# A change to a kernel

A Trainium2 kernel in raw Bass. Each change is traced through the code before it is run; then its result is given, and at the end why.

## The inputs

The reference program's inputs, by name, type and shape:

~~~text
L0_attn_x: float32 [16, 512, 128]
L0_attn_Wq: float32 [1024, 128]
L0_attn_Wk: float32 [256, 128]
L0_attn_Wv: float32 [256, 128]
L0_attn_Wo: float32 [128, 1024]
L0_attn_qA: float32 [8, 128]
L0_attn_qB: float32 [1024, 8]
L0_attn_kA: float32 [8, 128]
L0_attn_kB: float32 [256, 8]
L0_attn_vA: float32 [8, 128]
L0_attn_vB: float32 [256, 8]
L0_attn_oA: float32 [8, 1024]
L0_attn_oB: float32 [128, 8]
L0_ffn_router_w: float32 [128, 64]
L0_ffn_router_b: float32 [64]
L0_ffn_w1: float32 [64, 128, 32]
L0_ffn_b1: float32 [64, 32]
L0_ffn_w2: float32 [64, 32, 128]
L0_ffn_b2: float32 [64, 128]
L0_ffn_sw1: float32 [2, 128, 256]
L0_ffn_sb1: float32 [2, 256]
L0_ffn_sw2: float32 [2, 256, 128]
L0_ffn_sb2: float32 [2, 128]
~~~

## The kernel

This version passes the check below. Parts that the changes do not touch are left out, as marked.

~~~python
from contextlib import ExitStack
import concourse.bass as bass
from concourse import mybir
F32 = mybir.dt.float32
F32R = mybir.dt.float32r
ALU = mybir.AluOpType
ACT = mybir.ActivationFunctionType
AX_X = mybir.AxisListType.X
P = 128
NQ, NKV, HD, RANK = 16, 4, 64, 8
HALF = HD // 2
NE, EH, TOPK = 64, 32, 8
# ... lines 13 to 15 left out
QK_SCALE = HD ** -0.5
class Batch:
    def __init__(self, const, reg=None):
        self.const, self.reg = const, reg
        self.parity = const % 2
    def plus(self, n):
        return Batch(self.const + n, self.reg)
    def index(self):
        return self.const if self.reg is None else self.reg * 2 + self.const
    def nth(self, per_batch, k):
        base = self.const * per_batch + k
# ... lines 27 to 35 stand in the diff
    GP = PAIRS // NKV
    PERIODS = PAIRS * TT // 2
    AHEAD = 5
    ALL = NB * PERIODS
    QKV = (NQ + 2 * NKV) * HD
    OCH = QKV // P
    PROJ = TT * (QKV // 512)
    EC = NE * EH // P
    EPC = P // EH
    SC = ES * HS // P
# ... lines 46 to 51 stand in the diff
    def sb(name, shape, dt=F32):
        return ctx.enter_context(nc.sbuf_tensor(name, shape, dt))
    def psum(name):
        return ctx.enter_context(nc.psum_tensor(name, [P, 512], F32))
    def sem(name):
        return ctx.enter_context(nc.semaphore(name))
# ... lines 58 to 60 left out
    k_pair = [sb("k_pair0", [P, NKV, 2, S], F32R)]
    q_block = [None, None, None]
    q_block[2] = sb("q_block2", [P, 2, 4, S], F32R)
    q_block[0] = sb("q_block0", [P, 2, 4, S], F32R)
    at_block1 = next_tensor()
    q_block[1] = sb("q_block1", [P, 2, 4, S], F32R)
    k_pair.append(sb("k_pair1", [P, NKV, 2, S], F32R))
    at_probs = next_tensor()
    probs = sb("probs", [P, 4, 2, S])
# ... lines 70 to 73 left out
    xt_hi = sb("xt_hi", [P, S], F32R)
    xt_lo = sb("xt_lo", [P, S], F32R)
# ... lines 76 to 78 left out
    v_sb = [sb("v_sb0", [P, TT, NKV * HD])]
    x_in = sb("x_in", [P, TT, D])
    x_norm = sb("x_norm", [P, TT, D])
    v_sb.append(sb("v_sb1", [P, TT, NKV * HD]))
    probs_sum = sb("probs_sum", [P, 2, 2, S])
    O_RING = PAIRS + 2
    o_t = sb("o_t", [P, O_RING, S])
    wo_hi = sb("wo_hi", [P, PAIRS, D], F32R)
    wo_lo = sb("wo_lo", [P, PAIRS, D], F32R)
    o_hi = sb("o_hi", [P, 2, S], F32R)
    o_lo = sb("o_lo", [P, 2, S], F32R)
# ... lines 90 to 104 stand in the diff
    stats = sb("stats", [P, 4, TT, 6])
    mean_var = sb("mean_var", [P, 4, TT, 2])
    rstd = sb("rstd", [P, 4, TT])
    minus_half = sb("minus_half", [P, TT])
    eps = sb("eps", [P, TT])
    def over(start, *tensors):
        placed = []
        for name, shape, dt in tensors:
            placed.append(nc.alloc_sbuf_tensor_at(name, shape, dt, offset=start))
            size = 4
            for n in shape[1:]:
                size *= n
            start += size
        return placed
    w1_hi, w1_lo, w2_hi, w2_lo, spread = over(
# ... lines 120 to 124 left out
        ("spread", [P, EC * P], F32R))
    hidden, gated, gated_hi, gated_lo = over(
        at_block1,
        ("hidden", [P, HIDDEN, S], F32),
        ("gated", [P, GATED, S], F32),
        ("gated_hi", [P, SPLITS, S], F32R),
        ("gated_lo", [P, SPLITS, S], F32R))
# ... lines 132 to 135 left out
    xe_t, xe_hi0, xe_hi1, xe_lo0, xe_lo1, weight_t0 = over(
# ... lines 137 to 140 left out
        ("xe_lo0", [P, S], F32R),
        ("xe_lo1", [P, S], F32R),
        ("weight_t0", [P, S], F32R))
    weight_t1, weight_split, logits, expo, chosen, weights, ye_t, xe_again = over(
        at_work,
        ("weight_t1", [P, S], F32R),
# ... lines 147 to 151 left out
        ("ye_t", [P, S], F32),
        ("xe_again", [P, TT, D], F32))
    out_sb, = over(at_v0, ("out_sb", [P, TT, D], F32))
# ... lines 155 to 164 left out
    small = sb("small", [P, 5, TT])
    w_raw, b_raw, wo_raw = over(
        at_probs,
# ... lines 168 to 177 stand in the diff
    lora_a = o_flat[:, 1792:1792 + 3 * P].rearrange("p (o d) -> p o d", o=3)
    oa_raw = o_flat[:, 2304:2304 + 1024]
    wo_fold = o_t[:, 0:2, :]
    ps_pair = [ctx.enter_context(nc.psum_tensor(f"ps_pair{i}", [P, 2, 512], F32)) for i in range(2)]
    ps_out = psum("ps_out")
    ps_prep = psum("ps_prep")
    ps_post = psum("ps_post")
    ps_sum = psum("ps_sum")
    half_bank = [ps_pair[i // 2][:, i % 2, :] for i in range(4)]
    ps_hidden = half_bank[0:2]
    ps_weight = half_bank[2:4] + [ps_sum[:]]
    ps_y = [ps_out, ps_post]
    ident_loaded = sem("ident_loaded")
    const_loaded = sem("const_loaded")
# ... lines 192 to 196 left out
    set_dve = sem("set_dve")
# ... lines 198 to 216 left out
    post_chain = sem("post_chain")
    xt_hi_done = sem("xt_hi_done")
    roped = sem("roped")
# ... lines 220 to 230 stand in the diff
    projected = sem("projected")
    y_copied = sem("y_copied")
    post_stat = sem("post_stat")
    post_rstd = sem("post_rstd")
    x_again_loaded = sem("x_again_loaded")
    post_dve = sem("post_dve")
# ... lines 237 to 243 left out
    set_act2 = sem("set_act2")
    set_dve2 = sem("set_dve2")
# ... lines 246 to 288 left out
    for c in range(1, NB):
        first = (c - 1) * PERIODS
        prep_jobs[first - 1, 3] = ("x", c, 0)
        for n in range(PROJ):
            prep_jobs[first + PROJ_AT[n], 1] = ("proj", c, n)
            prep_jobs[first + TURN_AT[n][0], TURN_AT[n][1]] = ("turn", c, n)
    prep_order = sorted(prep_jobs)
    assert len(prep_order) == ALL // 4 - 1 + (NB - 1) * (1 + 2 * PROJ)
    counted = [(0,) + job for job in first_jobs] + [(c, kind, n) for kind, c, n in (prep_jobs[at] for at in prep_order) if kind != "max"]
# ... lines 298 to 300 left out
    def job_at(t, side):
        return prep_jobs.get((t, side), (None, 0, 0))
    def prep_bank(c, job):
        if c == 0 and job[0] == "proj":
            return half_bank[job[1] % 3]
        if c == 0 and job[0] == "turn":
# ... lines 307 to 322 stand in the diff
                 "logits": -2, "shift": -1, "exp": 0, "top": 2, "match": 3, "pick": 4, "weigh": 5,
                 "turn_weights": 8, "copy": 9}
    ROUTER_FIRST = {"rstd": 0, "stats": 0, "norm0": 1, "norm1": 1, "norm2": 1, "norm3": 2, "turn": 3, "split": 4,
# ... lines 326 to 335 left out
    x1_tiles = x1_dram.rearrange("b (t p) d -> p (b t) d", p=P)
    out_tiles = out.rearrange("b (t p) d -> p (b t) d", p=P)
    block = ctx.enter_context(nc.Block())
    def slots(slot):
        for n in range(NB):
            slot(Batch(n), left=NB - 1 - n, first=n == 0)
    def routed(b, c, stage):
        at = ROUTER_AT[stage]
        if b.const == 0 and c == ROUTER_FIRST[stage]:
            return Batch(1)
        if at < 0 and c == at + CHUNKS and b.const + 2 < NB:
            return b.plus(2)
        if at >= 0 and c == at and b.const > 0 and b.const + 1 < NB:
            return b.plus(1)
        return None
    def chunk(b, c):
        return b.const * CHUNKS + c
# ... lines 353 to 355 left out
    def _(sp):
        sp.dma_start(ident[:], ident_d).then_inc(ident_loaded, 16)
        sp.dma_start(x_in[:], x_tiles[:, 0:TT, :]).then_inc(x_loaded, 16)
        sp.dma_start(b_raw[:, 0:8, :], qB.rearrange("(o p) r -> p o r", p=P)).then_inc(b_loaded, 16)
        sp.dma_start(b_raw[:, 8:10, :], kB.rearrange("(o p) r -> p o r", p=P)).then_inc(b_loaded, 16)
        sp.dma_start(b_raw[:, 10:12, :], vB.rearrange("(o p) r -> p o r", p=P)).then_inc(b_loaded, 16)
# ... lines 362 to 371 stand in the diff
        sp.dma_start(bias_rows[EC:CHUNKS, :], sb1.rearrange("e (c h) -> (e c) h", h=P)).then_inc(loaded_small, 16)
        sp.dma_start(bias_rows[CHUNKS:CHUNKS + ES, :], sb2).then_inc(loaded_small, 16)
        sp.dma_start(b2_sb[0:NE, :], b2).then_inc(loaded_small, 16)
        sp.dma_start(b2_sb[NE:2 * NE, :], b2).then_inc(loaded_small, 16)
# ... lines 376 to 380 left out
            sp.dma_start(x1_tiles[:, bass.ds(a.index() * TT, TT), :], x1).then_inc(x1_stored, 16)
        def load_x_again(a):
# ... lines 383 to 388 stand in the diff
        def load_again(a):
            if a.has(1, 0):
# ... lines 391 to 395 left out
        def load_experts():
            sp.wait_ge(stacked, PROJ * NB)
            sp.dma_start(w1_sb[:, 0:EC * P].rearrange("d (e h) -> d e h", e=NE), w1.rearrange("e d h -> d e h")).then_inc(loaded_w1, 16)
            sp.dma_start(w1_sb[:, EC * P:CHUNKS * P].rearrange("d (e h) -> d e h", e=ES), sw1.rearrange("e d h -> d e h")).then_inc(loaded_w1, 16)
            sp.dma_start(w2_sb[:, 0:EC * D].rearrange("p (c d) -> p c d", d=D), w2.rearrange("(c e) h d -> (e h) c d", e=EPC)).then_inc(loaded_w2, 16)
            sp.dma_start(w2_sb[:, EC * D:CHUNKS * D].rearrange("p (c d) -> p c d", d=D), sw2.rearrange("e (c h) d -> h (e c) d", h=P)).then_inc(loaded_w2, 16)
        def load_spread():
            sp.wait_ge(pv_done, ALL - PERIODS)
            sp.dma_start(spread_raw[:], spread_d).then_inc(loaded_spread, 16)
        def load_first_x1():
            sp.wait_ge(x1_stored, 16)
            sp.wait_ge(set_dve2, 4 + 2 * PIECES)
            sp.dma_start(x_in[:], x1_tiles[:, 0:TT, :]).then_inc(xe_loaded, 16)
        def slot(b, left=0, first=False):
            if left >= 2:
                load_x(b.plus(2))
            if not left:
                load_experts()
# ... lines 414 to 419 stand in the diff
            if left >= 2:
                load_x1(b.plus(2))
            if not first:
                load_again(b.plus(-1))
                store(b.plus(-1))
# ... lines 425 to 430 stand in the diff
        sp.wait_ge(x1_stored, 16 * NB)
        sp.wait_ge(set_dve2, SET_DVE)
# ... lines 433 to 437 left out
    def _(pool):
# ... lines 439 to 441 left out
        def rstd_of(which, b, stat, done, chain, chain_value):
            pool.wait_ge(stat, b.nth(1, 1))
            nc.gpsimd.tensor_tensor(rstd[:, which, :], mean_var[:, which, :, 1], eps[:], ALU.add).then_inc(chain, 1)
            pool.wait_ge(chain, chain_value)
            nc.gpsimd.tensor_tensor(rstd[:, which, :], rstd[:, which, :], minus_half[:], ALU.pow).then_inc(done, 1)
        def rotate(c, n):
            pool.wait_ge(roped, c * PROJ + n + 1)
            if tile_and_columns(n)[1] < 2:
# ... lines 450 to 452 left out
                nc.gpsimd.tensor_tensor(c4[:, :, 1, :], c4[:, :, 1, :], s4[:, :, 0, :], ALU.add).then_inc(rope_sum, 1)
# ... lines 454 to 456 left out
            part = [[products[:, a, :, e, :].unsqueeze(2).to_broadcast([P, NKV, 2, HALF]) for e in range(2)] for a in range(2)]
            nc.gpsimd.tensor_tensor(twice[:, :, :, 0, :], part[0][0], part[1][1], ALU.subtract)
            nc.gpsimd.tensor_tensor(twice[:, :, :, 1, :], part[0][1], part[1][0], ALU.add).then_inc(rope_sum, 1)
        def add_probs(t):
# ... lines 461 to 466 left out
            if t % 2 == 0:
                nc.gpsimd.tensor_tensor(total, probs[:, at, :, :], probs[:, at + 1, :, :], ALU.add).then_inc(add_done, 1)
            else:
                pool.wait_ge(exp_done, 2 * t + 1)
                pool.wait_ge(add_done, t)
                nc.gpsimd.tensor_tensor(total, total, probs[:, at, :, :], ALU.add).then_inc(half_added, 1)
                pool.wait_ge(exp_done, 2 * t + 2)
                pool.wait_ge(half_added, t // 2 + 1)
                nc.gpsimd.tensor_tensor(total, total, probs[:, at + 1, :, :], ALU.add).then_inc(add_done, 1)
# ... lines 476 to 489 left out
        def slot(b):
            for r in range(PERIODS):
# ... lines 492 to 501 left out
                kind, c, n = job_at(t, 1)
                if kind == "proj":
                    rotate(c, n)
        def experts_slot(b, left=0, first=False):
# ... lines 506 to 522 left out
        for pair in range(PAIRS):
# ... lines 524 to 530 left out
    def _(act):
        def x_hi(c):
            act.wait_ge(prep_pe, prepared(c, ("x", 0)))
            nc.scalar.activation(xt_hi[:], ps_prep[:], ACT.Copy).then_inc(xt_hi_done, 1)
        def stack_hi(c, n):
# ... lines 536 to 538 left out
            bank = prep_bank(c, ("turn", n))
            if col < 2:
# ... lines 541 to 543 left out
                nc.scalar.activation(q_block[(2 * c + col) % 3][:, 0, :, cols], bank.rearrange("p (h t) -> p h t", h=4),
                                     ACT.Copy).then_inc(stacked_hi, 1)
# ... lines 546 to 548 left out
            nc.scalar.activation(k_pair[c % 2][:, :, 0, cols], bank.rearrange("p (h t) -> p h t", h=NKV), ACT.Copy).then_inc(stacked_hi, 1)
# ... lines 550 to 556 left out
        def copy_max(g):
            act.wait_ge(max_turned, g + 1)
            nc.scalar.activation(max_rows[:, g % 2, :], ps_prep[:], ACT.Copy).then_inc(max_ready, 1)
        def copy_out(n):
            act.wait_ge(pv_done, 2 * n + 2)
# ... lines 562 to 570 stand in the diff
            if n >= 2:
                act.wait_ge(projected, n - 1)
            nc.scalar.activation(o_hi[:, n % 2, :], o_t[:, n % O_RING, :], ACT.Copy).then_inc(o_high, 1)
        def copy_y(a):
            act.wait_ge(projected, (a + 1) * PAIRS)
            if a > 0:
                act.wait_ge(x1_stored, 16 * a)
            nc.scalar.activation(y_t[:], ps_post[:], ACT.Copy).then_inc(y_copied, 1)
        def round_xe(c):
# ... lines 580 to 582 left out
            nc.scalar.activation(xe_hi[c.parity][:], ps_prep[:], ACT.Copy).then_inc(xe_rounded, 1)
        def activate(b, c):
            g = chunk(b, c)
            act.wait_ge(up_done, g + 1)
            if c < EC:
                if g >= HIDDEN:
                    act.wait_ge(weighted, routed_until(g - HIDDEN))
                dst = hidden[:, g % HIDDEN, :]
            else:
                act.wait_ge(gated_lo_done, g - GATED + 1)
                dst = gated[:, g % GATED, :]
            nc.scalar.activation(dst, ps_hidden[c % 2], ACT.Silu, bias=bias_cols[:, c:c + 1]).then_inc(activated, 1)
        def gate_hi(b, c):
# ... lines 596 to 602 left out
            nc.scalar.activation(gated_hi[:, g % SPLITS, :], gated[:, g % GATED, :], ACT.Copy).then_inc(gated_hi_done, 1)
# ... lines 604 to 606 left out
        def slot(b):
            last = b == NB - 1
            for r in range(PERIODS):
                t = b * PERIODS + r
                kind, c, n = job_at(t - 1, 3)
                if kind == "turn":
                    stack_hi(c, n)
                if kind == "x" and t > 0:
                    x_hi(c)
                if kind == "max":
# ... lines 617 to 621 left out
                kind, c, n = job_at(t, 2)
                if kind == "turn":
                    stack_hi(c, n)
                if last and r == A_BIAS:
                    act.wait_ge(set_pe2, 1)
                    nc.scalar.activation(bias_cols[:], ps_prep[:, 0:CHUNKS + ES], ACT.Copy).then_inc(set_act2, 1)
                if last and r == A_TURN:
# ... lines 629 to 636 stand in the diff
                    copy_out(t // 2 - 1)
        def experts_slot(b, left=0, first=False):
            for c in range(CHUNKS):
                if c + LEAD < CHUNKS:
                    activate(b, c + LEAD)
                elif left:
                    activate(b.plus(1), c + LEAD - CHUNKS)
                if c + LEAD - ROUND_LAG < CHUNKS:
                    gate_hi(b, c + LEAD - ROUND_LAG)
                elif left:
                    gate_hi(b.plus(1), c + LEAD - ROUND_LAG - CHUNKS)
# ... lines 648 to 662 left out
        nc.scalar.activation(lora_b[:, 0:4, :], half_bank[0][0:RANK, :], ACT.Copy, scale=LORA_SCALE)
        nc.scalar.activation(lora_b[:, 4:8, :], half_bank[1][0:RANK, :], ACT.Copy, scale=LORA_SCALE)
        nc.scalar.activation(lora_b[:, 8:12, :], half_bank[2][0:RANK, :], ACT.Copy, scale=LORA_SCALE)
        nc.scalar.activation(lora_b[:, 12, :], half_bank[3][0:RANK, 0:P], ACT.Copy, scale=LORA_SCALE).then_inc(set_act, 1)
        for n in range(3):
            act.wait_ge(set_pe, 2 + n)
            for c0, c1, is_v in ((0, 512, False),) if n < 2 else ((0, 256, False), (256, 512, True)):
                src, dst = half_bank[n][:, c0:c1], w_fold[:, n, c0:c1]
# ... lines 671 to 673 left out
                last = nc.scalar.activation(dst, src, ACT.Copy, scale=QK_SCALE if n < 2 else 1.0)
            last.then_inc(set_act, 1)
        for n in range(PROJ):
            if n == 1:
                act.wait_ge(set_pe, 5)
                nc.scalar.activation(wo_fold[:, 0, :], ps_out[:], ACT.Copy)
                nc.scalar.activation(wo_fold[:, 1, :], ps_post[:], ACT.Copy).then_inc(set_act, 1)
            stack_hi(0, n)
        copy_max(0)
# ... lines 683 to 697 stand in the diff
    @block.vector
    def _(dve):
        def variance(which, src, stat):
# ... lines 701 to 706 left out
        def normalise(which, out, src, t):
            return nc.vector.tensor_scalar(out[:, t, :], src[:, t, :], mean_var[:, which, t, 0:1], rstd[:, which, t:t + 1],
                                           ALU.subtract, ALU.mult)
# ... lines 710 to 722 left out
        def rope_products(c, n):
# ... lines 724 to 726 left out
            bank = prep_bank(c, ("proj", n))
# ... lines 728 to 730 left out
            nc.vector.tensor_tensor(rope_c[r][:, 0:width].rearrange("p (h i) -> p h i", i=HALF), src, cs, ALU.mult)
            if col == 2:
                if c >= 2:
                    dve.wait_ge(pv_done, (c - 1) * PERIODS)
                nc.vector.tensor_copy(v_sb[c % 2][:, tt, :], bank[:, width:512])
            dst = rope_s[r][:, 0:512] if col < 2 else rope_c[r][:, width:512]
            nc.vector.tensor_tensor(dst.rearrange("p (h i) -> p h i", i=HALF), src, sn,
                                    ALU.mult).then_inc(roped, 1)
        def stack_lo(c, n):
            tt, col = tile_and_columns(n)
            cols = slice(tt * P, tt * P + P)
            bank = prep_bank(c, ("turn", n))
            dve.wait_ge(stacked_hi, c * PROJ + n + 1)
            if col < 2:
                q = q_block[(2 * c + col) % 3]
                nc.vector.tensor_tensor(q[:, 1, :, cols], bank.rearrange("p (h t) -> p h t", h=4), q[:, 0, :, cols].bitcast(F32),
# ... lines 747 to 749 left out
            nc.vector.tensor_tensor(heads[:, :, 1, :], bank.rearrange("p (h t) -> p h t", h=NKV), heads[:, :, 0, :].bitcast(F32),
                                    ALU.subtract).then_inc(stacked, 1)
        def maxima(u):
            c, i = u // 2, u % 2
            group, pair, qt = c // 4, c % PERIODS // 2, 2 * (c % 2) + i
            dve.wait_ge(s_done, u + 1)
            if c % 4 == 0 and i == 0 and group >= 2:
                dve.wait_ge(max_turned, group - 1)
# ... lines 758 to 773 stand in the diff
        def y_norm(a):
            dve.wait_ge(post_rstd, a + 1)
            for t in range(TT):
                last = normalise(1, x1, ps_post[:].rearrange("p (t d) -> p t d", t=TT), t)
            last.then_inc(post_dve, 1)
        def residual(a):
            dve.wait_ge(post_dve, a + 1)
            dve.wait_ge(x_again_loaded, 16 * (a + 1))
            nc.vector.tensor_tensor(x1, x1, x_again[:], ALU.add).then_inc(x1_done, 1)
# ... lines 783 to 797 left out
        def per_token(k):
            return small[:, k, :].unsqueeze(2).to_broadcast([P, TT, NE])
        def shift_logits(c):
            dve.wait_ge(prep_pe2, c.nth(ROUTE_PE, 2))
            bias = router_bias[:].unsqueeze(1).to_broadcast([P, TT, NE])
            nc.vector.tensor_tensor(logits[:], ps_prep[:, 0:TT * NE].rearrange("p (t e) -> p t e", t=TT), bias, ALU.add).then_inc(route_dve, 1)
# ... lines 804 to 806 left out
            nc.vector.tensor_tensor(logits[:], logits[:], per_token(0), ALU.add).then_inc(route_dve, 1)
# ... lines 808 to 822 left out
        def weigh(c):
# ... lines 824 to 827 left out
            nc.vector.tensor_tensor(weight_split[:], weights[:].unsqueeze(2).to_broadcast(twice),
                                    small[:, 4, :].unsqueeze(2).unsqueeze(3).to_broadcast(twice), ALU.mult).then_inc(weight_ready, 1)
# ... lines 830 to 837 left out
        def weigh_hidden(b, c):
            g = chunk(b, c)
            dve.wait_ge(activated, g + 1)
            if g >= GATED:
                dve.wait_ge(gated_lo_done, g - GATED + 1)
            nc.vector.tensor_tensor(gated[:, g % GATED, :], hidden[:, g % HIDDEN, :], ps_weight[c % 3], ALU.mult).then_inc(weighted, 1)
        def copy_ye(b):
# ... lines 845 to 847 left out
            nc.vector.tensor_scalar(ye_t[:], ps_y[b.parity][:], sb2_sum[:, 0:1], None, ALU.add).then_inc(ye_copied, 1)
# ... lines 849 to 858 left out
        def ye_sum(a):
            dve.wait_ge(post_dve2, a.nth(1, 1))
            dve.wait_ge(xe_again_loaded, a.nth(16, 16))
            nc.vector.tensor_tensor(out_sb[:], out_sb[:], xe_again[:], ALU.add).then_inc(out_done, 1)
# ... lines 863 to 866 left out
        def split_weights(raw, hi, lo, loaded, piece, done_before):
# ... lines 868 to 870 left out
            nc.vector.tensor_copy(hi[:, cols], raw[:, cols]).then_inc(set_dve2, 1)
            dve.wait_ge(set_dve2, done_before + 2 * piece + 1)
            nc.vector.tensor_tensor(lo[:, cols], raw[:, cols], hi[:, cols].bitcast(F32), ALU.subtract).then_inc(set_dve2, 1)
        def ahead(r):
            if r == A_BIAS_SPLIT:
                dve.wait_ge(loaded_small, 7 * 16)
                dve.wait_ge(set_act2, 1)
                nc.vector.tensor_tensor(sb2_sum[:], bias_cols[:, CHUNKS:CHUNKS + 1], bias_cols[:, CHUNKS + 1:CHUNKS + 2], ALU.add).then_inc(set_dve2, 1)
                nc.vector.tensor_copy(b2_hi[:], b2_sb[:]).then_inc(set_dve2, 1)
                dve.wait_ge(set_dve2, 2)
                nc.vector.tensor_tensor(b2_lo[:], b2_sb[:], b2_hi[:].bitcast(F32), ALU.subtract).then_inc(set_dve2, 1)
            if A_W1_SPLIT <= r < A_W1_SPLIT + PIECES:
                split_weights(w1_sb, w1_hi, w1_lo, loaded_w1, r - A_W1_SPLIT, 3)
            if r == A_SPREAD_COPY:
                dve.wait_ge(loaded_spread, 16)
                dve.wait_ge(st_done, 2 * (ALL - PERIODS // 2))
                nc.vector.tensor_copy(spread[:], spread_raw[:]).then_inc(set_dve2, 1)
# ... lines 888 to 902 left out
                copy_weights(Batch(0))
        def slot(b):
# ... lines 905 to 912 stand in the diff
                if kind == "x" and t > 0:
                    x_lo(c)
                if r == Y_NORMED and b > 0:
# ... lines 916 to 923 stand in the diff
                if t + AHEAD < ALL:
                    maxima(2 * (t + AHEAD))
                    maxima(2 * (t + AHEAD) + 1)
                kind, c, n = job_at(t, 2)
                if kind == "turn":
# ... lines 929 to 936 stand in the diff
                    norm_x_out(b + 2)
                if r == Y_NORMED and b > 0:
                    y_norm(b - 1)
                    residual(b - 1)
                if last:
                    ahead(r)
        def experts_slot(b, left=0, first=False):
            for c in range(CHUNKS):
                if c + LEAD < EC:
                    weigh_hidden(b, c + LEAD)
                elif left and c + LEAD >= CHUNKS:
                    weigh_hidden(b.plus(1), c + LEAD - CHUNKS)
                if not first and c == Y_COPIED:
# ... lines 950 to 954 left out
                if not first and c == Y_STATS:
                    ye_stats(b.plus(-1))
                if not first and c == Y_NORM:
                    ye_norm(b.plus(-1))
                if not first and c == Y_SUM:
                    ye_sum(b.plus(-1))
        nc.vector.memset(neg_max[:], 0.0)
# ... lines 962 to 970 stand in the diff
            nc.vector.tensor_copy(wqkv_hi[:, cols], w_fold[:, n, :]).then_inc(set_dve, 1)
            dve.wait_ge(set_dve, 2 + 2 * n)
            nc.vector.tensor_tensor(wqkv_lo[:, cols], w_fold[:, n, :], wqkv_hi[:, cols].bitcast(F32), ALU.subtract).then_inc(set_dve, 1)
# ... lines 974 to 980 left out
        nc.vector.tensor_copy(wo_hi[:].rearrange("p (a c) d -> p a (c d)", a=2), wo_fold).then_inc(set_dve, 1)
        dve.wait_ge(set_dve, 8)
        nc.vector.tensor_tensor(wo_lo[:].rearrange("p (a c) d -> p a (c d)", a=2), wo_fold,
                                wo_hi[:].rearrange("p (a c) d -> p a (c d)", a=2).bitcast(F32), ALU.subtract).then_inc(set_dve, 1)
        norm_x_out(1)
        for u in range(2 * AHEAD):
            maxima(u)
        x_lo(1)
# ... lines 989 to 1003 stand in the diff
        ye_norm(Batch(NB - 1))
        ye_sum(Batch(NB - 1))
    @block.tensor
    def _(pe):
        mm, turn = nc.tensor.matmul, nc.tensor.transpose
        def turn_x(c):
            pe.wait_ge(prep_dve, c + 1)
            for t in range(TT):
                last = turn(ps_prep[:, t * P:(t + 1) * P], x_norm[:, t, :], ident[:])
            last.then_inc(prep_pe, 1)
        def wait_first_free(job):
            kind, n = job
            if kind == "proj" and n == 0:
                pe.wait_ge(prep_free, 1)
            if kind == "proj" and n >= 3:
                pe.wait_ge(roped, n - 2)
            if kind == "turn" and n >= 2:
                pe.wait_ge(stacked, n - 1)
        def wait_prep_free(t, side):
            k = prep_order.index((t, side))
# ... lines 1024 to 1027 left out
        def wait_prep_read(job):
            kind, c, n = job
            if kind == "x":
# ... lines 1031 to 1037 left out
        def do_job(c, job):
            n, bank = job[1], prep_bank(c, job)
# ... lines 1040 to 1043 left out
            if job[0] == "proj":
                rows, cols = slice(tt * P, tt * P + P), slice(col * 512, col * 512 + 512)
                mm(bank, xt_hi[:, rows], wqkv_hi[:, cols], start=True, stop=False)
                mm(bank, xt_hi[:, rows], wqkv_lo[:, cols], start=False, stop=False)
                mm(bank, xt_lo[:, rows], wqkv_hi[:, cols], start=False, stop=True).then_inc(prep_pe, 1)
# ... lines 1049 to 1054 left out
        def scores(u, ahead=True):
# ... lines 1056 to 1064 left out
            for j in range(2):
                rows = slice(j * HD, j * HD + HD)
# ... lines 1067 to 1073 left out
        def scores_t(s):
# ... lines 1075 to 1087 left out
            for j, rows in enumerate(halves):
                mm(ps_pair[i][:, j, :], k[rows, 0, :], q_lo[rows, :], start=False, stop=False)
            for j, rows in enumerate(halves):
                mm(ps_pair[i][:, j, :], k[rows, 1, :], q_hi[rows, :], start=False, stop=False)
            for j, rows in enumerate(halves):
                last = mm(ps_pair[i][:, j, :], sel_max[rows, pair % GP, :], max_rows[rows, t // 4 % 2, :], start=False, stop=True)
            last.then_inc(st_done, 1)
        def attend(t):
# ... lines 1096 to 1099 left out
            for s in (2 * t, 2 * t + 1):
                pair, kt = step(s)
                for j in range(2):
                    kv = pair // GP
                    last = mm(ps_out[HD * j:HD * j + HD, :], v_sb[b % 2][:, kt, kv * HD:(kv + 1) * HD], probs[:, s % 4, j, :],
                              start=(kt == 0), stop=(kt == TT - 1))
            last.then_inc(pv_done, 1)
        def row_sums(n):
            b, pair = n // PAIRS, n % PAIRS
            pe.wait_ge(add_done, 2 * n + 2)
            if pair == 0 and b > 0:
                pe.wait_ge(inv_done, b)
            for j in range(2):
                for half in range(2):
                    g = 32 * (2 * j + half)
# ... lines 1115 to 1138 stand in the diff
            mm(ps_post[:], wo_lo[:, pair, :], o_hi[:, n % 2, :], start=False, stop=False)
            mm(ps_post[:], wo_hi[:, pair, :], o_lo[:, n % 2, :], start=False, stop=(pair == PAIRS - 1)).then_inc(projected, 1)
        def turn_y(a):
            pe.wait_ge(y_copied, a + 1)
            for t in range(TT):
                last = turn(ps_post[:, t * P:(t + 1) * P], y_t[:, t * P:(t + 1) * P], ident[:])
            last.then_inc(y_turned, 1)
        def turn_xe(c):
# ... lines 1147 to 1149 left out
            for t in range(TT):
                last = turn(ps_prep[:, t * P:(t + 1) * P], x_norm[:, t, :], ident[:])
            last.then_inc(prep_pe2, 1)
        def make_logits(c):
            pe.wait_ge(xe_copied, c.nth(1, 1))
            pe.wait_ge(split_dve, c.nth(1, 1))
            for t in range(TT):
                last = mm(ps_prep[:, t * NE:(t + 1) * NE], xe_t[:, t * P:(t + 1) * P], router_sb[:], start=True, stop=True)
            last.then_inc(prep_pe2, 1)
        def turn_weights(c):
            pe.wait_ge(weight_ready, c.nth(1, 1))
            for t in range(TT):
                last = turn(ps_prep[:, t * P:(t + 1) * P], weight_split[:, t, :, :].rearrange("p a e -> p (a e)"), ident[:])
            last.then_inc(prep_pe2, 1)
        def up(b, c):
            if c == 0:
                pe.wait_ge(split_dve, b.nth(1, 1))
                pe.wait_ge(route_dve, b.nth(ROUTE, ROUTE))
            if c < EC:
                if b.has(EC, max(c - 2, 0)):
                    pe.wait_ge(weighted, b.nth(EC, max(c - 2, 0)))
                mm(ps_weight[c % 3], spread[:, c * P:(c + 1) * P], weight_t[b.parity][:], start=True, stop=True)
            if b.has(CHUNKS, c - 1):
                pe.wait_ge(activated, b.nth(CHUNKS, c - 1))
            cols = slice(c * P, (c + 1) * P)
            out = ps_hidden[c % 2]
            mm(out, w1_hi[:, cols], xe_hi[b.parity][:], start=True, stop=False)
            mm(out, w1_hi[:, cols], xe_lo[b.parity][:], start=False, stop=False)
            mm(out, w1_lo[:, cols], xe_hi[b.parity][:], start=False, stop=True).then_inc(up_done, 1)
        def down(b, c):
            out = ps_y[b.parity][:]
            if c == 0:
                if b.reg is None and b.const == 1:
                    pe.wait_ge(post_dve, NB)
# ... lines 1184 to 1191 left out
            mm(out, w2_hi[:, c * D:(c + 1) * D], gated_lo[:, chunk(b, c) % SPLITS, :], start=False, stop=(c == CHUNKS - 1)).then_inc(down_done, 1)
        def turn_ye(a):
            pe.wait_ge(ye_copied, a.nth(1, 1))
            for t in range(TT):
                last = turn(ps_y[a.parity][:, t * P:(t + 1) * P], ye_t[:, t * P:(t + 1) * P], ident[:])
            last.then_inc(post_pe2, 1)
        def prepare(t, side):
            kind, c, n = job_at(t, side)
            if kind is None:
                return
            wait_prep_free(t, side)
            if kind == "max":
                turn_max(c)
            else:
                do_job(c, (kind, n))
        def ahead(r, side):
            if side == 1 and r == A_BIAS:
                pe.wait_ge(loaded_small, 7 * 16)
                pe.wait_ge(stacked, PROJ * NB)
                turn(ps_prep[:, 0:CHUNKS + ES], bias_rows[:], ident[0:CHUNKS + ES, 0:CHUNKS + ES]).then_inc(set_pe2, 1)
            if side == 1 and r == A_BIAS + 1:
                pe.wait_ge(set_act2, 1)
            if side == 1 and r == A_TURN:
                pe.wait_ge(max_ready, 4 * NB)
                turn_xe(Batch(0))
            if side == 2 and r == A_LOGITS:
                make_logits(Batch(0))
            if side == 1 and r == A_TURN_W:
                turn_weights(Batch(0))
        def slot(b):
            for r in range(PERIODS):
# ... lines 1223 to 1230 stand in the diff
                if b > 0 and O_PROJ <= r < O_PROJ + PAIRS:
                    project(b - 1, r - O_PROJ)
                if t + AHEAD < ALL:
# ... lines 1234 to 1237 left out
                    attend(t - 1)
                if t % 2 == 0 and t > 0:
                    row_sums(t // 2 - 1)
# ... lines 1241 to 1248 stand in the diff
            for c in range(CHUNKS):
                down(b, c)
                if c + LEAD < CHUNKS:
                    up(b, c + LEAD)
                elif left:
                    up(b.plus(1), c + LEAD - CHUNKS)
# ... lines 1255 to 1263 left out
                if not first and c == Y_TURN:
# ... lines 1265 to 1268 left out
        for o in range(OCH):
            turn(half_bank[o // 4][0:RANK, o % 4 * P:(o % 4 + 1) * P], b_raw[:, o, :], ident[:])
        turn(half_bank[3][0:RANK, 0:P], b_raw[:, OCH, :], ident[:]).then_inc(set_pe, 1)
        pe.wait_ge(set_act, 1)
        pe.wait_ge(w_loaded, 7 * 16)
        for o in range(OCH):
            out = half_bank[o // 4][:, o % 4 * P:(o % 4 + 1) * P]
            mm(out, w_raw[:, o, :], ident[:], start=True, stop=False)
            last = mm(out, lora_a[:, lora_of(o), :], lora_b[:, o, :], start=False, stop=True)
            if o % 4 == 3:
                last.then_inc(set_pe, 1)
        pe.wait_ge(set_dve, 7)
        for job in first_jobs[1:]:
            if job == ("turn", 0):
                pe.wait_ge(wo_loaded, 16)
                for o in range(PAIRS):
                    out = (ps_out, ps_post)[o // 4][:, o % 4 * P:(o % 4 + 1) * P]
                    mm(out, wo_raw[:, o * P:(o + 1) * P], ident[:], start=True, stop=False)
                    last = mm(out, oa_raw[:, o * P:(o + 1) * P], lora_b[:, OCH, :], start=False, stop=True)
# ... lines 1288 to 1296 left out
        pe.wait_ge(set_dve, 9)
        for b in range(NB):
            slot(b)
# ... lines 1300 to 1324 stand in the diff
def _constants(seq):
    import numpy as np
    inv_freq = (1.0 / np.float32(10000.0) ** (np.arange(0, HD, 2, dtype=np.float32) / np.float32(HD))).astype(np.float32)
    freqs = np.arange(seq, dtype=np.float32)[:, None] * inv_freq[None, :]
# ... lines 1329 to 1350 stand in the diff
    from concourse import mybir as _mybir
    from concourse.bass_utils import run_bass_kernel_spmd as _run
    nc = _bacc.Bacc("TRN2", target_bir_lowering=False, num_devices=1)
    arrays = {f"in_{name}_dram": _np.ascontiguousarray(inputs[name]) for name in _INS}
    shape = inputs['L0_attn_x'].shape
    arrays.update({f"const_{name}_dram": a for name, a in _constants(shape[1]).items()})
    args = [nc.dram_tensor(name, a.shape, _mybir.dt.from_np(a.dtype), kind="ExternalInput").ap()
            for name, a in arrays.items()]
    args.append(nc.dram_tensor("out_0_dram", shape, _mybir.dt.float32, kind="ExternalOutput").ap())
    layer_kernel(nc, *args)
    r = _run(nc, [arrays], core_ids=[0])
    return r.results[0]["out_0_dram"]
~~~

## The check

Each version is built for the chip and then run in the instruction-level simulator with its race detector on. The run must end, and the outputs must be finite and agree with the reference within bounds. A version can fail by a data race, a semaphore race, a deadlock, NaN or inf, wrong values, a read of memory that it has not written, or a refusal by the build. The simulator fills memory that was never written with NaN and refuses most reads of bytes that still belong to an earlier tile. The race detector takes semaphore waits and drains, with what follows from them, as order. Queue order serves between TensorE's matmuls and transposes, except in the row-tile case below; on another engine it does not order a compute instruction's write after an earlier compute instruction's read, whatever the distance. It also counts as data races, when nothing orders them, two engines on one PSUM bank and 32-partition quadrant, reads included; two matmuls from different row tiles of one tiling mode into one bank and quadrant; and two Pool instructions in which different Q7 cores both read or both write the same 16 partitions, the cores being counted from each operand's start partition. A wait on an engine's compute instruction covers its earlier compute instructions. Most reads of SBUF or PSUM bytes last written under another tensor's name are refused, padding included.

## Change 1, to the kernel above

~~~diff
--- before.py
+++ after.py
@@ -27,9 +27,9 @@
         return base if self.reg is None else self.reg * (2 * per_batch) + base
     def has(self, per_batch, k):
         return self.const * per_batch + k > 0
-def layer_program(nc, ctx, args, x1_dram, out):
+def layer_program(nc, ctx, args, x1_dram, inverse_dram, out):
     (x, Wq, Wk, Wv, Wo, qA, qB, kA, kB, vA, vB, oA, oB, router_w, router_b,
-     w1, b1, w2, b2, sw1, sb1, sw2, sb2, cos_t, sin_t, ident_d, sel_d, sel_m_d, one_hot_d, low_rows_d, spread_d) = args
+     w1, b1, w2, b2, sw1, sb1, sw2, sb2, cos_t, sin_t, ident_d, sel_m_d, one_hot_d, spread_d) = args
     NB, S, D = x.shape
     TT = S // P
     PAIRS = NQ // 2
@@ -46,6 +46,7 @@
     CHUNKS = EC + SC
     LEAD = 7
     ROUND_LAG = 2
+    EARLY = 5
     HIDDEN, GATED, SPLITS = 3, 5, 8
     assert D == P and S == 512 and NB % 2 == 0 and NB >= 4
     assert (2 * (NB - 1)) % 3 == 0 and PERIODS == 16
@@ -90,15 +91,13 @@
     cos_sb = sb("cos_sb", [P, TT, HALF])
     sin_sb = sb("sin_sb", [P, TT, HALF])
     ident = sb("ident", [P, P])
-    sel = sb("sel", [P, PAIRS, 2, P], F32R)
     sel_max = sb("sel_max", [P, GP, P], F32R)
     one_hot = sb("one_hot", [P, PAIRS, 32])
-    low_rows = sb("low_rows", [P, 1])
     neg_max = sb("neg_max", [P, 2, TT, P])
     max_rows = sb("max_rows", [P, 2, S], F32R)
     inv_sum = sb("inv_sum", [P, S // 2])
-    inv_hi = sb("inv_hi", [P, S // 2], F32R)
-    inv_split = sb("inv_split", [P, S // 2], F32R)
+    INV_RING = 4
+    inv_wide = sb("inv_wide", [P, INV_RING, S])
     y_t = sb("y_t", [P, S])
     x1 = y_t[:].rearrange("p (t d) -> p t d", t=TT)
     x_again = sb("x_again", [P, TT, D])
@@ -168,10 +167,9 @@
         ("w_raw", [P, OCH, P], F32),
         ("b_raw", [P, OCH + 1, RANK], F32),
         ("wo_raw", [P, PAIRS * P], F32))
-    w_fold, sel_raw, sel_max_raw = over(
+    w_fold, sel_max_raw = over(
         at_k0 + 16384,
         ("w_fold", [P, 3, 512], F32),
-        ("sel_raw", [P, PAIRS, 2, P], F32),
         ("sel_max_raw", [P, GP, P], F32))
     o_flat = o_t[0:RANK, :, :].rearrange("p a b -> p (a b)")
     lora_b = o_flat[:, 0:(OCH + 1) * P].rearrange("p (o d) -> p o d", o=OCH + 1)
@@ -220,11 +218,10 @@
     rope_sum = sem("rope_sum")
     stacked_hi = sem("stacked_hi")
     stacked = sem("stacked")
-    spread_done = sem("spread_done")
+    inv_stored = sem("inv_stored")
+    inv_loaded = [sem(f"inv_loaded{pair}") for pair in range(PAIRS)]
     y_turned = sem("y_turned")
     inv_done = sem("inv_done")
-    inv_hi_done = sem("inv_hi_done")
-    inv_lo_done = sem("inv_lo_done")
     scaled = sem("scaled")
     o_high = sem("o_high")
     o_low = sem("o_low")
@@ -307,16 +304,11 @@
             return (half_bank[3], ps_sum[:])[job[1] % 2]
         return ps_prep[:]
     X_STATS, X_NORM = 13, 14
-    INV_HI = 1
-    SPREAD = 2
+    INVERSE = 1
+    SCALE = 4
     O_SPLIT = 5
     O_PROJ = 6
     Y_COPY, Y_NORMED = 14, 15
-    def spread_at(r, side):
-        pair = 2 * (r - SPREAD) + (side == 4)
-        return pair if 0 <= pair < PAIRS else None
-    def spread_bank(pair, alone):
-        return half_bank[pair % 4] if alone else ps_post[:]
     def lora_of(o):
         return 0 if o < 8 else 1 if o < 10 else 2
     ROUTER_AT = {"rstd": -15, "stats": -14, "norm0": -11, "norm1": -10, "norm2": -9, "norm3": -8, "turn": -5, "split": -4,
@@ -362,10 +354,8 @@
         sp.dma_start(b_raw[:, 12, :], oB).then_inc(b_loaded, 16)
         sp.dma_start(cos_sb[:], cos_t).then_inc(const_loaded, 16)
         sp.dma_start(sin_sb[:], sin_t).then_inc(const_loaded, 16)
-        sp.dma_start(sel_raw[:], sel_d).then_inc(const_loaded, 16)
         sp.dma_start(sel_max_raw[:], sel_m_d).then_inc(const_loaded, 16)
         sp.dma_start(one_hot[:], one_hot_d).then_inc(const_loaded, 16)
-        sp.dma_start(low_rows[:], low_rows_d).then_inc(const_loaded, 16)
         sp.dma_start(router_sb[:], router_w).then_inc(loaded_small, 16)
         sp.dma_start(router_bias[:], router_b.partition_broadcast(P)).then_inc(loaded_small, 16)
         sp.dma_start(bias_rows[0:EC, :], b1.rearrange("(c e) h -> c (e h)", e=EPC)).then_inc(loaded_small, 16)
@@ -383,6 +373,22 @@
             if a.has(1, 0):
                 sp.wait_ge(x1_done, a.nth(1, 0))
             sp.dma_start(x_again[:], x_tiles[:, bass.ds(a.index() * TT, TT), :]).then_inc(x_again_loaded, 16)
+        def store_inverse(a):
+            sp.wait_ge(inv_done, a + 1)
+            rows = inv_sum[:].rearrange("(k r) s -> k r s", r=32)[:, 0:PAIRS, :]
+            sp.dma_start(inverse_dram[a].rearrange("n k s -> k n s"), rows).then_inc(inv_stored, 16)
+        def load_inverse(a, pair):
+            n = a * PAIRS + pair
+            if pair == 0:
+                sp.wait_ge(inv_stored, 16 * (a + 1))
+            if n >= INV_RING:
+                sp.wait_ge(scaled, n - INV_RING + 1)
+            source = inverse_dram[a, pair].rearrange("(j h) s -> j (h s)", j=2).unsqueeze(1).to_broadcast([2, HD, S])
+            sp.dma_start(inv_wide[:, n % INV_RING, :], source).then_inc(inv_loaded[pair], 16)
+        def inverses(a):
+            store_inverse(a)
+            for pair in range(PAIRS):
+                load_inverse(a, pair)
         def load_x1(c):
             sp.wait_ge(norm_dve, c.nth(1, 0))
             sp.dma_start(x_in[:], x1_tiles[:, bass.ds(c.index() * TT, TT), :]).then_inc(xe_loaded, 16)
@@ -414,6 +420,7 @@
                 load_spread()
                 load_first_x1()
             if not first:
+                inverses(b.const - 1)
                 load_x_again(b.plus(-1))
                 store_x1(b.plus(-1))
         def experts_slot(b, left=0, first=False):
@@ -425,6 +432,7 @@
         load_x(Batch(1))
         for b in range(NB):
             slot(Batch(b), left=NB - 1 - b, first=b == 0)
+        inverses(NB - 1)
         load_x_again(Batch(NB - 1))
         load_x1(Batch(1))
         store_x1(Batch(NB - 1))
@@ -562,9 +570,6 @@
             if n >= O_RING:
                 act.wait_ge(o_low, n + 1 - O_RING)
             nc.scalar.activation(o_t[:, n % O_RING, :], ps_out[:], ACT.Copy).then_inc(o_copied, 1)
-        def inverse_hi(a):
-            act.wait_ge(inv_done, a + 1)
-            nc.scalar.activation(inv_hi[:], inv_sum[:], ACT.Copy).then_inc(inv_hi_done, 1)
         def out_hi(a, pair):
             n = a * PAIRS + pair
             act.wait_ge(scaled, n + 1)
@@ -629,8 +634,6 @@
                     round_xe(Batch(0))
                 if last and r == A_SHIFT:
                     exponentials(Batch(0))
-                if b > 0 and r == INV_HI:
-                    inverse_hi(b - 1)
                 if b > 0 and O_SPLIT <= r < O_SPLIT + PAIRS:
                     out_hi(b - 1, r - O_SPLIT)
                 if t % 2 == 0 and t > 0:
@@ -683,15 +686,17 @@
         x_hi(1)
         for b in range(NB):
             slot(b)
-        inverse_hi(NB - 1)
         copy_out(NB * PAIRS - 1)
+        act.wait_ge(set_act2, 1)
+        act.wait_ge(set_dve2, 1)
+        for c in range(EARLY):
+            activate(Batch(0), c)
         for pair in range(PAIRS):
             out_hi(NB - 1, pair)
         copy_y(NB - 1)
-        act.wait_ge(set_act2, 1)
-        act.wait_ge(set_dve2, 1)
         for c in range(LEAD):
-            activate(Batch(0), c)
+            if c >= EARLY:
+                activate(Batch(0), c)
             if c >= ROUND_LAG:
                 gate_hi(Batch(0), c - ROUND_LAG)
         slots(experts_slot)
@@ -758,16 +763,14 @@
             nc.vector.reduce_max(neg_max[:, group % 2, qt, pair % GP:P:HD], ps_pair[i][:], AX_X, negate=True).then_inc(max_done, 1)
         def inverse(a):
             dve.wait_ge(sums_done, (a + 1) * PAIRS)
+            if a > 0:
+                dve.wait_ge(inv_stored, 16 * a)
             nc.vector.reciprocal(inv_sum[:], ps_sum[:, 0:S // 2]).then_inc(inv_done, 1)
-        def inverse_lo(a):
-            dve.wait_ge(inv_hi_done, a + 1)
-            nc.vector.scalar_tensor_tensor(inv_split[:], inv_hi[:].bitcast(F32), low_rows[:, 0:1], inv_sum[:],
-                                           ALU.mult, ALU.add).then_inc(inv_lo_done, 1)
-        def scale_out(a, pair, alone=False):
+        def scale_out(a, pair):
             n = a * PAIRS + pair
-            dve.wait_ge(spread_done, n + 1)
+            dve.wait_ge(inv_loaded[pair], 16 * (a + 1))
             dve.wait_ge(o_copied, n + 1)
-            nc.vector.tensor_tensor(o_t[:, n % O_RING, :], o_t[:, n % O_RING, :], spread_bank(pair, alone), ALU.mult).then_inc(scaled, 1)
+            nc.vector.tensor_tensor(o_t[:, n % O_RING, :], o_t[:, n % O_RING, :], inv_wide[:, n % INV_RING, :], ALU.mult).then_inc(scaled, 1)
         def y_stats(a):
             dve.wait_ge(y_turned, a + 1)
             variance(1, ps_post[:].rearrange("p (t d) -> p t d", t=TT), post_stat)
@@ -905,8 +908,6 @@
             last = b == NB - 1
             for r in range(PERIODS):
                 t = b * PERIODS + r
-                if b > 0 and spread_at(r - 1, 4) is not None:
-                    scale_out(b - 1, spread_at(r - 1, 4))
                 kind, c, n = job_at(t - 1, 3)
                 if kind == "turn":
                     stack_lo(c, n)
@@ -916,8 +917,6 @@
                     y_stats(b - 1)
                 if last and r == A_SHIFT:
                     shift_logits(Batch(0))
-                if b > 0 and spread_at(r, 1) is not None:
-                    scale_out(b - 1, spread_at(r, 1))
                 kind, c, n = job_at(t, 1)
                 if kind == "proj":
                     rope_products(c, n)
@@ -929,8 +928,8 @@
                     stack_lo(c, n)
                 if b > 0 and r == 0:
                     inverse(b - 1)
-                if b > 0 and r == INV_HI:
-                    inverse_lo(b - 1)
+                if b > 0 and SCALE <= r < SCALE + PAIRS:
+                    scale_out(b - 1, r - SCALE)
                 if r == X_STATS and b + 2 < NB:
                     norm_x(Batch(b + 2))
                 if r == X_NORM and b + 2 < NB:
@@ -962,9 +961,8 @@
         norm_x(Batch(0))
         norm_x_out(0)
         x_lo(0)
-        dve.wait_ge(const_loaded, 6 * 16)
-        nc.vector.tensor_copy(sel_max[:], sel_max_raw[:])
-        nc.vector.tensor_copy(sel[:], sel_raw[:]).then_inc(set_dve, 1)
+        dve.wait_ge(const_loaded, 4 * 16)
+        nc.vector.tensor_copy(sel_max[:], sel_max_raw[:]).then_inc(set_dve, 1)
         for n in range(3):
             cols = slice(512 * n, 512 * n + 512)
             dve.wait_ge(set_act, 2 + n)
@@ -989,15 +987,15 @@
         for b in range(NB):
             slot(b)
         inverse(NB - 1)
-        inverse_lo(NB - 1)
+        for c in range(EARLY):
+            weigh_hidden(Batch(0), c)
         for pair in range(PAIRS):
-            scale_out(NB - 1, pair, alone=True)
+            scale_out(NB - 1, pair)
         y_stats(NB - 1)
-        for k in range(LEAD):
-            weigh_hidden(Batch(0), k)
-            if k == 2:
-                y_norm(NB - 1)
-                residual(NB - 1)
+        for c in range(EARLY, LEAD):
+            weigh_hidden(Batch(0), c)
+        y_norm(NB - 1)
+        residual(NB - 1)
         slots(experts_slot)
         copy_ye(Batch(NB - 1))
         ye_stats(Batch(NB - 1))
@@ -1115,24 +1113,9 @@
                     last = mm(ps_sum[g:g + 32, 0:S // 2], one_hot[:, pair, :], probs_sum[:, n % 2, j, half * (S // 2):(half + 1) * (S // 2)],
                               start=(pair == 0), stop=(pair == PAIRS - 1))
             last.then_inc(sums_done, 1)
-        def spread_inverse(a, pair, alone=False):
-            if pair == 0:
-                pe.wait_ge(inv_lo_done, a + 1)
-                if not alone and a > 0:
-                    pe.wait_ge(post_dve, a)
-            elif not alone:
-                pe.wait_ge(scaled, a * PAIRS + pair)
-            elif pair >= 4:
-                pe.wait_ge(scaled, a * PAIRS + pair - 3)
-            bank = spread_bank(pair, alone)
-            for half in range(2):
-                last = mm(bank[:, half * (S // 2):(half + 1) * (S // 2)], sel[:, pair, half, :], inv_split[:], start=True, stop=True)
-            last.then_inc(spread_done, 1)
-        def project(a, pair, alone=False):
+        def project(a, pair):
             n = a * PAIRS + pair
-            if pair == 0 and not alone:
-                pe.wait_ge(scaled, a * PAIRS + PAIRS)
-            if pair == 0 and alone:
+            if pair == 0 and a > 0:
                 pe.wait_ge(post_dve, a)
             pe.wait_ge(o_low, n + 1)
             mm(ps_post[:], wo_hi[:, pair, :], o_hi[:, n % 2, :], start=(pair == 0), stop=False)
@@ -1223,8 +1206,6 @@
                 t = b * PERIODS + r
                 scores_t(2 * t)
                 scores_t(2 * t + 1)
-                if b > 0 and spread_at(r, 1) is not None:
-                    spread_inverse(b - 1, spread_at(r, 1))
                 if b == NB - 1:
                     ahead(r, 1)
                 prepare(t, 1)
@@ -1241,8 +1222,6 @@
                 prepare(t, 3)
                 if b > 0 and r == Y_COPY:
                     turn_y(b - 1)
-                if b > 0 and spread_at(r, 4) is not None:
-                    spread_inverse(b - 1, spread_at(r, 4))
                 if b == NB - 1:
                     ahead(r, 2)
         def experts_slot(b, left=0, first=False):
@@ -1300,25 +1279,25 @@
         attend(ALL - 1)
         row_sums(ALL // 2 - 1)
         a = NB - 1
-        for pair in range(PAIRS + 3):
-            if pair >= 3:
-                project(a, pair - 3, alone=True)
-            if pair < PAIRS:
-                spread_inverse(a, pair, alone=True)
         pe.wait_ge(set_dve2, SET_DVE)
-        for k in range(LEAD):
-            if k == 2:
-                turn_y(a)
-            up(Batch(0), k)
+        pe.wait_ge(inv_done, NB)
+        for c in range(EARLY):
+            up(Batch(0), c)
+        for pair in range(PAIRS):
+            project(a, pair)
+        for c in range(EARLY, LEAD):
+            up(Batch(0), c)
+        turn_y(a)
         slots(experts_slot)
         turn_ye(Batch(NB - 1))
 def layer_kernel(nc, x, Wq, Wk, Wv, Wo, qA, qB, kA, kB, vA, vB, oA, oB, router_w, router_b,
-                 w1, b1, w2, b2, sw1, sb1, sw2, sb2, cos_t, sin_t, ident_d, sel_d, sel_m_d, one_hot_d, low_rows_d, spread_d, out):
+                 w1, b1, w2, b2, sw1, sb1, sw2, sb2, cos_t, sin_t, ident_d, sel_m_d, one_hot_d, spread_d, out):
     x1_dram = nc.dram_tensor("x_after_attention", x.shape, F32, kind="Internal").ap()
+    inverse_dram = nc.dram_tensor("inverse_sums", (x.shape[0], NQ // 2, 4, x.shape[1] // 2), F32, kind="Internal").ap()
     with ExitStack() as ctx:
         layer_program(nc, ctx, (x, Wq, Wk, Wv, Wo, qA, qB, kA, kB, vA, vB, oA, oB, router_w, router_b,
-                                w1, b1, w2, b2, sw1, sb1, sw2, sb2, cos_t, sin_t, ident_d, sel_d, sel_m_d, one_hot_d, low_rows_d,
-                                spread_d), x1_dram, out)
+                                w1, b1, w2, b2, sw1, sb1, sw2, sb2, cos_t, sin_t, ident_d, sel_m_d, one_hot_d,
+                                spread_d), x1_dram, inverse_dram, out)
 _INS = ['L0_attn_x', 'L0_attn_Wq', 'L0_attn_Wk', 'L0_attn_Wv', 'L0_attn_Wo', 'L0_attn_qA', 'L0_attn_qB', 'L0_attn_kA',
         'L0_attn_kB', 'L0_attn_vA', 'L0_attn_vB', 'L0_attn_oA', 'L0_attn_oB', 'L0_ffn_router_w', 'L0_ffn_router_b',
         'L0_ffn_w1', 'L0_ffn_b1', 'L0_ffn_w2', 'L0_ffn_b2', 'L0_ffn_sw1', 'L0_ffn_sb1', 'L0_ffn_sw2', 'L0_ffn_sb2']
@@ -1329,22 +1308,15 @@
     def tiled(a):
         return np.ascontiguousarray(a.astype(np.float32).reshape(seq // P, P, HALF).transpose(1, 0, 2))
     pairs, row = NQ // 2, np.arange(P)
-    sel = np.zeros((P, pairs, 2, P), np.float32)
-    for half in range(2):
-        for odd in range(2):
-            for pair in range(pairs):
-                first = 32 * (2 * odd + half) + pair
-                sel[[first, first + 16], pair, half, odd * HD:odd * HD + HD] = 1
     sel_max = np.zeros((P, pairs // NKV, P), np.float32)
     for n in range(pairs // NKV):
         sel_max[[n, HD + n], n, :] = 1
     one_hot = np.zeros((P, pairs, 32), np.float32)
     one_hot[:] = (np.arange(32)[None, :] % pairs == np.arange(pairs)[:, None])[None]
-    low_rows = np.where(row % 32 < 16, 0.0, -1.0).astype(np.float32)[:, None]
     spread = np.zeros((P, NE * EH), np.float32)
     spread[:] = row[:, None] % NE == np.arange(NE * EH)[None, :] // EH
-    return {'cos': tiled(np.cos(freqs)), 'sin': tiled(np.sin(freqs)), 'ident': np.eye(P, dtype=np.float32), 'sel': sel,
-            'sel_max': sel_max, 'one_hot': one_hot, 'low_rows': low_rows, 'spread': spread}
+    return {'cos': tiled(np.cos(freqs)), 'sin': tiled(np.sin(freqs)), 'ident': np.eye(P, dtype=np.float32),
+            'sel_max': sel_max, 'one_hot': one_hot, 'spread': spread}
 def kernel(**inputs):
     import numpy as _np
     import concourse.bacc as _bacc
~~~

### Trace

1. Inventory, in diff order.
- Signature: adds `inverse_dram`; drops `sel_d` and `low_rows_d`.
- `EARLY = 5`.
- Buffers: `sel`, `low_rows`, `inv_hi`, `inv_split` go; `inv_wide` `[P, 4, 512]` comes. The overlay loses `sel_raw`.
- Semaphores: `spread_done`, `inv_hi_done`, `inv_lo_done` go; `inv_stored` and eight `inv_loaded[pair]` come.
- Constants: `INVERSE = 1`, `SCALE = 4`; the spread helpers go.
- SP setup: two constant loads go, leaving cos, sin, sel_max and one_hot.
- SP: `store_inverse`, `load_inverse`, `inverses`, called in `slot` and in the tail.
- ACT: `inverse_hi` goes; five `activate` calls move ahead of `out_hi`.
- DVE: `inverse` gains an `inv_stored` wait; `scale_out` reads `inv_wide` at r = 4..11; tail reordered.
- PE: `spread_inverse` goes; `project` waits `post_dve`; tail reordered.
- Host: DRAM scratch added, constants trimmed.

2. Space. `sel` was 8·2·128·4 = 8192 bytes and `inv_wide` is 4·512·4 = 8192. `inv_hi` and `inv_split` free 2048 more. The total shrinks.

3. Setup counts. `const_loaded` receives 4·16, and DVE waits `4 * 16`. `set_dve` still gets one increment, now on the `sel_max` copy. PE's waits for 7 and 9 keep their numbers.

4. Removed waits on `ps_post`. `spread_inverse` used to wait `post_dve >= a` before writing it. Now `project` does so with `if pair == 0 and a > 0: pe.wait_ge(post_dve, a)`. For a = 1 that is `y_norm(0)`, the last reader for batch 0. For a = 0 the setup readers are the ACT `wo_fold` copies, followed by the `wo_hi` and `wo_lo` operations, and PE waits `set_dve` 9. That closes it.

5. Ring of `inv_wide`. Loads n = 0..3 are free; n = 4 waits `scaled >= 1`, whose reader was slot 0. For n = 8 (a = 1, pair 0) the wait is `scaled >= 5`, again the last reader of slot 0. Each pair has its own semaphore, so two DMAs in flight do not share a count. For a = 1, pair 0 DVE waits 32.

6. `inv_sum` reuse. `inverse(1)` waits `inv_stored >= 16`, so the store's read of batch 0 has ended before the overwrite. The load waits `inv_stored >= 16(a+1)`, so DRAM is written before it is read.

7. Store access pattern. `rows = inv_sum[:].rearrange("(k r) s -> k r s", r=32)[:, 0:PAIRS, :]` has shape [4, 8, 256]; its second dimension steps one partition. The Trainium skill's DMA page says such an SBUF-side pattern builds and runs but is mis-addressed on the chip, the later step staying inside the partition. On that reading seven of eight rows would come from bytes after `inv_sum`. Whether the simulator follows the chip or the flat index is not shown. This stays an open second fault.

8. Order on SP, middle trip. In slot 1 SP does `load_x(3)` (if NB > 4, or left = 2 with NB = 4), then `inverses(0)`. `store_inverse(0)` waits `inv_done >= 1`, which DVE gives at r = 0 of slot 1. Loads 0..3 follow, and loads 4..7 wait `scaled` 1..4 from r = 4..7. The scale for pair 4 is at r = 8, after `scaled` 1. No cycle appears here, given that `load_x` waits on earlier work.

9. Order on SP, last slot, b = NB-1, left = 0. Program order is `load_experts()`, `load_spread()`, `load_first_x1()`, and only then `inverses(b.const - 1)`. The middle one waits `pv_done >= ALL - PERIODS`, met near the start of this slot. `load_first_x1` waits `x1_stored >= 16`, met from batch 0, and `sp.wait_ge(set_dve2, 4 + 2 * PIECES)`. Who reaches that value?

10. DVE `ahead(r)` raises `set_dve2` by 3 in the bias step, by 2 per w1 piece (2·PIECES), and by 1 in the spread copy: 4 + 2·PIECES in all. The spread copy comes after `dve.wait_ge(st_done, 2 * (ALL - PERIODS // 2))`, which is 2(ALL-8). PE issues two `scores_t` per t, so that value is reached after t = ALL-9, which is r = 7 of the last slot.

11. Where is DVE meanwhile? At r = 4 of the last slot it executes `scale_out(NB-2, 0)`, ahead of `ahead(4)`, with `dve.wait_ge(inv_loaded[0], 16 * (NB - 1))`. The load that supplies this increment is in `inverses(NB-2)`, behind SP's `set_dve2` wait. So the spread copy would have to come from `ahead(0..3)`.

12. Can it? `A_SPREAD_COPY` is left out, so both cases are taken. If it is 4 or more, DVE never gets past `scale_out` at r = 4. If it is 3 or less, DVE waits for `st_done` from PE's r = 7. PE at r = 6 first runs `project(NB-2, 0)`, which waits `o_low >= 8(NB-2)+1`. That needs `out_hi`, and `out_hi` waits `scaled >= 8(NB-2)+1`, the same blocked scale. Both cases close a cycle.

13. Could hidden w2 split increments (lines 888 to 902) fill the count instead? They would have to complete the threshold within r = 0..3, alongside the bias step and one w1 piece per r. The wait guards `x_in` in the same phase as the spread copy, and nothing printed shows such early increments. The old code had no such cycle, since `scale_out` depended on PE's `spread_done` and not on SP.

14. Tail banks. `up(0, 2)` writes `ps_sum`; PE first waits `inv_done >= NB`, the end of DVE's read. `up(0, 3)` waits `weighted >= 1`, and `up(0, 4)` waits 2. ACT `activate(0..4)` precedes `out_hi`, and DVE weighs 0..4 before scaling; each waits only on the previous stage. PE's `project` follows `up(4)`. No further cycle, though the tail is not reached.

15. Weighing. The cycle SP (`set_dve2`) → DVE (`inv_loaded[0]`) → SP holds on every schedule in the last attention slot. The partition-stepping store is met earlier, in slot 1, but harms only if the simulator addresses like the chip. The forecast is a hang in the last slot, with the store pattern as the rival.

Verdict before the run: it deadlocks (chance of passing: 5 in 100).

### Result

The version was refused by the build.

~~~text
AssertionError: Cannot rearrange SBTensorHandle or PSumTensorHandle across different partitions
  line 434, in _: slot(Batch(b), left=NB - 1 - b, first=b == 0)
  line 423, in slot: inverses(b.const - 1)
  line 389, in inverses: store_inverse(a)
  line 378, in store_inverse: rows = inv_sum[:].rearrange("(k r) s -> k r s", r=32)[:, 0:PAIRS, :]
~~~

## Trying a fix

Step 7 found this store: the "(k r) s" rearrange splits the 128 partitions of `inv_sum`, which the build refuses. Four direct slices, counted as 64 per batch, supply the same rows. Steps 9 to 12 found the hang behind it: `inverses` must precede `load_first_x1`, yet follow the expert loads.

~~~diff
--- before.py
+++ after.py
@@ -376,14 +376,16 @@
         def store_inverse(a):
             sp.wait_ge(inv_done, a + 1)
-            rows = inv_sum[:].rearrange("(k r) s -> k r s", r=32)[:, 0:PAIRS, :]
-            sp.dma_start(inverse_dram[a].rearrange("n k s -> k n s"), rows).then_inc(inv_stored, 16)
+            for k in range(4):
+                sp.dma_start(inverse_dram[a, :, k, :], inv_sum[32 * k:32 * k + PAIRS, :]).then_inc(inv_stored, 16)
         def load_inverse(a, pair):
             n = a * PAIRS + pair
             if pair == 0:
-                sp.wait_ge(inv_stored, 16 * (a + 1))
+                sp.wait_ge(inv_stored, 64 * (a + 1))
             if n >= INV_RING:
                 sp.wait_ge(scaled, n - INV_RING + 1)
-            source = inverse_dram[a, pair].rearrange("(j h) s -> j (h s)", j=2).unsqueeze(1).to_broadcast([2, HD, S])
-            sp.dma_start(inv_wide[:, n % INV_RING, :], source).then_inc(inv_loaded[pair], 16)
+            source = inverse_dram[a, pair].rearrange("(j h) s -> j (h s)", j=2)
+            for j in range(2):
+                sp.dma_start(inv_wide[j * HD:(j + 1) * HD, n % INV_RING, :],
+                             source[j:j + 1, :].to_broadcast([HD, S])).then_inc(inv_loaded[pair], 16)
         def inverses(a):
             store_inverse(a)
@@ -419,7 +421,9 @@
                 load_experts()
                 load_spread()
+            if not first:
+                inverses(b.const - 1)
+            if not left:
                 load_first_x1()
             if not first:
-                inverses(b.const - 1)
                 load_x_again(b.plus(-1))
                 store_x1(b.plus(-1))
@@ -765,9 +769,9 @@
             dve.wait_ge(sums_done, (a + 1) * PAIRS)
             if a > 0:
-                dve.wait_ge(inv_stored, 16 * a)
+                dve.wait_ge(inv_stored, 64 * a)
             nc.vector.reciprocal(inv_sum[:], ps_sum[:, 0:S // 2]).then_inc(inv_done, 1)
         def scale_out(a, pair):
             n = a * PAIRS + pair
-            dve.wait_ge(inv_loaded[pair], 16 * (a + 1))
+            dve.wait_ge(inv_loaded[pair], 32 * (a + 1))
             dve.wait_ge(o_copied, n + 1)
             nc.vector.tensor_tensor(o_t[:, n % O_RING, :], o_t[:, n % O_RING, :], inv_wide[:, n % INV_RING, :], ALU.mult).then_inc(scaled, 1)
~~~

Each store now names 8 partitions from 32k. The loads are split per head as well, since [2, 64, 512] into [128, 512] regroups partitions; `inv_loaded` therefore counts 32 per batch. In the last slot SP finishes `inverses` once `scaled` covers pair 3 at r = 7, then waits for the spread copy. Space is unchanged. The risk is a left-out consumer of `x_in` placed before r = 7, or an unseen fault in the reordered tail. Chance of passing: 77 in 100.

The patched version passed the check.

The run confirms that the three edits together pass; the patched version was not run on a chip. No run tested the move of `inverses` or the split load alone. The forecast's "regroups partitions" is false: the load's `[2, HD, S]` dimensions are in DRAM. Its claim that `inverses` must follow the expert loads rests on the left-out `A_W1_SPLIT`. The patch cures the refused store. It also doubles the load DMAs.

## Why change 1 failed

The rule comes from the message: an SBUF or PSUM handle cannot be rearranged "across different partitions". The first dimension of `inv_sum` is the partition dimension, and "(k r) s -> k r s" splits it into two dimensions.

The Trainium skill's page on DMA has a related rule, that partitions come from dim 0 only, and says such a pattern builds and runs but mis-addresses. Here the builder refuses the expression first.

Before the change no such view was needed: the inverses stayed on chip, and PE spread them with `sel`.

On a chip. The build refuses this version, so no program exists and nothing reaches a chip.

The trace in hindsight. Step 7 quoted the refused line and named its defect, a second dimension that steps partitions. It then took the skill page's "builds and runs" as settling the build, asked only how the simulator would address it, and ranked the line behind the hang. Step 15 repeated that by saying the store matters only if the simulator addresses like the chip. What was not asked is whether the builder would form the pattern at all. The printed code held a hint: the other on-chip views whose rearrange is printed, such as `o_t[0:RANK, :, :].rearrange("p a b -> p (a b)")`, keep the leading dimension whole and first.

The arithmetic of steps 9 to 12 recounts correctly, but no run reached that hang: the build stopped before it, and the patched version mended the store and the order on SP together.

Step 14 is too short where it says that each `activate` and weighing waits only on the previous stage. With `HIDDEN` = 3, `activate` for c = 3 and 4 also waits `weighted`, which DVE raises for earlier chunks. This did not bear on the result.

To carry over. When a change applies `rearrange` to an SBUF or PSUM tensor, check first whether the pattern splits the partition dimension, and treat that as a possible build refusal before ranking any runtime fault. Here four partition slices with the regrouping on the DRAM side avoid it, and a wait that needs all the rows must then count all four DMAs.
